# A change to a kernel

A Trainium2 kernel in Tile. Each change is traced through the code before it is run; then its result is given, and at the end why.

## The inputs

From the reference program:

~~~python
kernel_name = 'mk_cond_seq_d2_seqx_r4_95e627'
~~~

The reference program's inputs, by name, type and shape:

~~~text
x: float32 [4, 512, 288]
cond_1152: float32 [4, 288]
L0_cond_w_adaln: float32 [288, 1728]
L0_cond_b_adaln: float32 [1728]
L0_cond_w_qkv: float32 [288, 864]
L0_cond_b_qkv: float32 [864]
L0_cond_w_proj: float32 [288, 288]
L0_cond_b_proj: float32 [288]
L0_cond_w_gate: float32 [288, 4]
L0_cond_w1: float32 [4, 288, 1152]
L0_cond_b1: float32 [4, 1152]
L0_cond_w2: float32 [4, 1152, 288]
L0_cond_b2: float32 [4, 288]
L1_cond_P: float32 [288, 64]
L1_cond_W: float32 [2016, 288]
L1_cond_b: float32 [2016]
~~~

## The kernel

This version passes the check below. Parts that the changes do not touch are left out, as marked.

~~~python
import math
from contextlib import ExitStack
import concourse.bass as bass
import concourse.tile as tile
from concourse import mybir
from concourse.bass import ds, ts
from concourse.masks import make_identity
from concourse._compat import with_exitstack
F32 = mybir.dt.float32
I32 = mybir.dt.int32
AF = mybir.ActivationFunctionType
ALU = mybir.AluOpType
AX = mybir.AxisListType
PSUM = bass.MemoryType.PSUM
DRAM = bass.MemoryType.DRAM
P = 128
# ... lines 17 to 19 left out
SQUARINGS_FAST = 6
SQUARINGS = 20
TAYLOR = 16
HALVES = 2
# ... lines 24 to 27 left out
THETA2 = 4.0
# ... lines 29 to 52 left out
):
    nc = tc.nc
    B, N, C = x.shape
    CC = C // 3
    NK = 3
    NT = N // P
    TT = B * NT
    NG = w_qk.shape[2] // P
    NH = NG * 4
    E, _, H = w1.shape
    NF = H // P
    D = pT.shape[0]
    NV = br.shape[0]
    SCALE = float(HD) ** -0.5
    const = ctx.enter_context(tc.tile_pool(name="const", bufs=1))
    big = ctx.enter_context(tc.tile_pool(name="big", bufs=1))
    ident = const.tile([P, P], F32, name="ident")
# ... lines 70 to 89 left out
    A = big.tile([D, B, D], F32, name="A")
# ... lines 91 to 123 left out
    with tc.tile_pool(name="ada", bufs=1) as ada, tc.tile_pool(
# ... lines 125 to 170 left out
    with tc.tile_pool(name="skew", bufs=1, side="right") as skew, tc.tile_pool(
        name="ps_sk", bufs=1, space=PSUM
    ) as ps_sk:
# ... lines 174 to 183 left out
            pa = ps_sk.tile([B, QV], F32, tag="pa", name=f"pa{i}")
# ... lines 185 to 191 left out
        at = 0
# ... lines 193 to 196 left out
        um = skew.tile([D, B, D], F32, name="um")
        for b in range(B):
            nc.sync.dma_start(out=um[:, b, :], in_=up[b : b + 1])
        pt = ps_sk.tile([D, B, D], F32, name="pt")
# ... lines 201 to 204 left out
    with ExitStack() as s1:
# ... lines 206 to 208 left out
        small = s1.enter_context(tc.tile_pool(name="small", bufs=4))
        ps_s = s1.enter_context(tc.tile_pool(name="ps_s", bufs=1, space=PSUM))
        ps_av = s1.enter_context(tc.tile_pool(name="ps_av", bufs=1, space=PSUM))
        ps_m = s1.enter_context(tc.tile_pool(name="ps_m", bufs=3, space=PSUM))
# ... lines 213 to 236 left out
        def layernorm_T(b, which, dst):
# ... lines 238 to 255 left out
            for k in range(NK):
                pt = ps_m.tile([P, N], F32, tag="m", name=f"pt{which}{b}{k}")
# ... lines 258 to 453 left out
        for t, pr in STEPS:
# ... lines 455 to 475 left out
    with ExitStack() as s2:
        rot = s2.enter_context(tc.tile_pool(name="rot", bufs=1))
        rs2 = s2.enter_context(tc.tile_pool(name="rs2", bufs=2))
        hp = s2.enter_context(tc.tile_pool(name="hp", bufs=2))
        accp = s2.enter_context(tc.tile_pool(name="accp", bufs=1))
        fin = s2.enter_context(tc.tile_pool(name="fin", bufs=1))
        dram = s2.enter_context(tc.tile_pool(name="dram", bufs=1, space=DRAM))
        wexp2 = s2.enter_context(tc.tile_pool(name="wexp2", bufs=2))
        ps_q = s2.enter_context(tc.tile_pool(name="ps_q", bufs=1, space=PSUM))
        ps_h = s2.enter_context(tc.tile_pool(name="ps_h", bufs=3, space=PSUM))
        ps_o = s2.enter_context(tc.tile_pool(name="ps_o", bufs=3, space=PSUM))
        ps_f = s2.enter_context(tc.tile_pool(name="ps_f", bufs=1, space=PSUM))
        weights2 = [expert_weights2(0), expert_weights2(1)]
        pt = rot.tile([D, C], F32, name="pt")
# ... lines 490 to 497 left out
        uT = rot.tile([D, C], F32, name="uT")
# ... lines 499 to 507 left out
        def reflect(m, w, k, name):
            pr = rs2.tile([D, C], F32, tag="pr", name=f"pr{name}")
# ... lines 510 to 515 left out
        for j in range(D):
# ... lines 517 to 531 left out
            sq = rs2.tile([D, C], F32, tag="sq", name=f"sq{j}")
# ... lines 533 to 557 left out
        fs = rot.tile([D, B], F32, name="fs")
        for b in range(B):
            sq = rs2.tile([D, C], F32, tag="sq", name=f"sqa{b}")
# ... lines 561 to 569 left out
        pf = ps_q.tile([D, 512], F32, tag="q", name="pf")
        nc.tensor.matmul(pf[:, :B], ones, fs, start=True, stop=True)
        need = rot.tile([D, SQUARINGS, B], F32, name="need")
        nc.vector.tensor_copy(fs, pf[:, :B])
        shrink = rot.tile([D, B], F32, name="shrink")
        nc.vector.memset(shrink, 1.0)
        for k in range(SQUARINGS):
# ... lines 577 to 579 left out
            fk = rs2.tile([D, B], F32, tag="fk", name=f"fk{k}")
# ... lines 581 to 585 left out
        An = rot.tile([D, B, D], F32, name="An")
        nc.vector.tensor_scalar_mul(An, A, -1.0)
        I4 = rot.tile([D, B, D], F32, name="I4")
        for b in range(B):
            nc.gpsimd.tensor_copy(I4[:, b, :], ident[:D, :D])
        XY = rot.tile([D, 2, B, D], F32, name="XY")
        X, Y = XY[:, 0], XY[:, 1]
# ... lines 593 to 600 left out
        pa = ps_q.tile([D, B, D], F32, tag="q", name="pxt")
# ... lines 602 to 604 left out
        for k in range(SQUARINGS):
# ... lines 606 to 613 left out
            for i in range(2):
                nc.vector.copy_predicated(
                    XY[:, i],
                    need[:, k, :].bitcast(I32).unsqueeze(2).to_broadcast([D, B, D]),
                    pa[:, i],
                )
        nc.vector.tensor_sub(X, X, I4)
        for c0 in range(D - G, -1, -G):
# ... lines 622 to 626 left out
            for i in range(G - 1, -1, -1):
                j = c0 + i
                reflect(uT[:, j:], wl[:, i, i:n], kap[:, j : j + 1], f"b{j}")
        UR = rot.tile([CC, NK, B, D], F32, name="UR")
        for k in range(NK):
            pa = ps_q.tile([P, B, D], F32, tag="q", name=f"pu{k}")
            nc.tensor.matmul(
                pa[:CC].rearrange("p b d -> p (b d)"),
                uT[:, ts(k, CC)],
                X.rearrange("p b d -> p (b d)"),
# ... lines 637 to 639 left out
            nc.vector.tensor_copy(UR[:, k], pa[:CC])
        acc = accp.tile([P, TT, C], F32, name="acc")
        for b in range(B):
            pc = ps_f.tile([P, N], F32, tag="f", name=f"pc{b}")
            for t in range(NT):
                nc.tensor.transpose(pc[:E, ts(t, P)], cw[:, b * NT + t, :], ident)
            cwT = fin.tile([E, N], F32, tag="cwT", name=f"cwT{b}")
# ... lines 647 to 686 left out
        def finish(b):
# ... lines 688 to 691 left out
            xT = fin.tile([CC, NK, N], F32, tag="xT", name=f"xT{b}")
            for k in range(NK):
                pt = ps_f.tile([P, N], F32, tag="f", name=f"pxT{b}{k}")
                for t in range(NT):
                    nc.tensor.transpose(
                        pt[:CC, ts(t, P)], xs[:, b * NT + t, ds(k * CC, CC)], ident
                    )
                nc.vector.tensor_copy(xT[:, k, :], pt[:CC, :])
            pz = ps_f.tile([P, N], F32, tag="f", name=f"pz{b}")
            for k in range(NK):
                nc.tensor.matmul(
                    pz[:D, :],
                    UR[:, k, b, :],
# ... lines 705 to 708 left out
            zT = fin.tile([D, N], F32, tag="zT", name=f"zT{b}")
            nc.scalar.copy(zT, pz[:D, :])
            for t in range(NT):
                po = ps_o.tile([P, C], F32, tag="o", name=f"py{b}{t}")
                nc.tensor.matmul(po, zT[:, ts(t, P)], uT, start=True, stop=True)
# ... lines 714 to 753 left out
):
    nc = tc.nc
    B, N, C = x.shape
    CC = C // 3
    NK = 3
    NT = N // P
    TT = B * NT
    NG = w_qk.shape[2] // P
    NH = NG * 4
    E, _, H = w1.shape
    NF = H // P
    D = pT.shape[0]
    NV = br.shape[0]
    SCALE = float(HD) ** -0.5
# ... lines 768 to 776 left out
        )
    )
    const = ctx.enter_context(tc.tile_pool(name="const", bufs=1))
    big = ctx.enter_context(tc.tile_pool(name="big", bufs=1))
    ident = const.tile([P, P], F32, name="ident")
    make_identity(nc, ident)
# ... lines 783 to 794 stand in the diff
    slots = [dram.tile([SLOTS, ROW], F32, name=f"slots{h}") for h in range(HALVES)]
    chosen = [
        dram.tile([B * N // HALVES * 2, C], F32, name=f"chosen{h}")
        for h in range(HALVES)
    ]
    brow = [const.tile([P, E + 1], I32, name=f"brow{h}") for h in range(HALVES)]
    b1r = const.tile([P, HALVES, E, NF], F32, name="b1r")
# ... lines 802 to 830 left out
    ps_m = ctx.enter_context(tc.tile_pool(name="ps_m", bufs=2, space=PSUM))
    third, banks = [], [0]
    def bank(shape, name):
        banks[0] += 1
        if third and banks[0] % 3 == 0:
            return third[0].tile(shape, F32, tag="n", name=name)
        return ps_m.tile(shape, F32, tag="m", name=name)
    rt = ctx.enter_context(tc.tile_pool(name="rt", bufs=1))
    small = ctx.enter_context(tc.tile_pool(name="small", bufs=4))
    rot = ctx.enter_context(tc.tile_pool(name="rot", bufs=1))
    rs2 = ctx.enter_context(tc.tile_pool(name="rs2", bufs=2))
    wp = rt.tile([P, NG, C], F32, name="wp")
    modrow = rt.tile([P, 2, B, C], F32, name="modrow")
    with ExitStack() as s1:
# ... lines 845 to 859 left out
        bqk = const.tile([P, 2, NG], F32, name="bqk")
# ... lines 861 to 867 left out
        wqk = wat.tile([CC, NK, 2, NG * P], F32, name="wqk")
# ... lines 869 to 886 left out
        pt = rot.tile([D, C], F32, name="pt")
        nc.sync.dma_start(out=pt, in_=pT)
# ... lines 889 to 900 left out
        def shift_scale():
            pm = bank([P, 2, NK, B], "pm")
            for i in range(2):
# ... lines 904 to 912 left out
                nc.vector.scalar_tensor_tensor(
                    modT[:, i],
                    pm[:CC, i],
                    float(i),
                    badT[:, i, :].unsqueeze(2).to_broadcast([CC, NK, B]),
# ... lines 918 to 936 left out
        nc.gpsimd.affine_select(
            out=below,
            in_=below,
            compare_op=ALU.is_gt,
# ... lines 941 to 945 left out
        every = const.tile([P, P], F32, name="every")
        nc.gpsimd.memset(every, 1.0)
        behind = const.tile([D, D], F32, name="behind")
        nc.gpsimd.memset(behind, 1.0)
        nc.gpsimd.affine_select(
            out=behind,
            in_=behind,
            compare_op=ALU.is_gt,
# ... lines 954 to 958 left out
        nc.gpsimd.memset(norms, 0.0)
        nextslot = const.tile([P, HALVES, E], F32, name="nextslot")
        lastslot = const.tile([P, HALVES, E], F32, name="lastslot")
# ... lines 962 to 965 left out
        for e in range(E):
            nc.gpsimd.memset(bounds[:, 0, :, e : e + 1], float(FIRST[e]))
            nc.gpsimd.memset(bounds[:, 1, :, e : e + 1], float(FIRST[e] + CAPS[e]))
            nc.gpsimd.memset(expert[:, :, e : e + 1], float(e))
            nc.gpsimd.memset(ranks[:, e, :], float(e))
            nc.gpsimd.memset(tie[:, e : e + 1], float(E - 1 - e))
        token2i = const.tile([P, TT // HALVES], I32, name="token2i")
        nc.gpsimd.iota(
            token2i, pattern=[[2 * P, TT // HALVES]], base=0, channel_multiplier=2
        )
        token2 = const.tile([P, TT // HALVES], F32, name="token2")
        nc.gpsimd.tensor_copy(token2, token2i)
        rank = const.tile([P, NT, E], F32, name="rank")
        for e in range(E):
            nc.gpsimd.memset(rank[:, :, e : e + 1], float(E - e))
# ... lines 981 to 1005 left out
        def modulate_T(b, which, xh, k, dst):
            pt = bank([P, N], f"pt{which}{b}{k}")
            for t in range(NT):
                nc.tensor.transpose(
                    pt[:CC, ts(t, P)], xh[:, t, ds(k * CC, CC)], ident
                )
            nc.scalar.activation(
                dst[:, k, :],
                pt[:CC, :],
# ... lines 1015 to 1018 left out
        def clear_slots():
            def clear(h, i):
                nc.gpsimd.dma_start(out=slots[h][ts(i, P), :], in_=empty)
            return [
                lambda h=h, i=i: clear(h, i)
                for h in range(HALVES)
# ... lines 1025 to 1027 left out
        def gate_vectors():
            rows = small.tile([P, C], F32, tag="og", name="wgrows", bufs=2)[:E]
            wgd = dram.tile([E, C], F32, name="wgd")
            def turn():
                pw = bank([P, N], "pwg")
                for k in range(NK):
                    nc.tensor.transpose(
                        pw[:E, ts(k, CC)], wgT[:, k, :], ident[:CC, :CC]
                    )
                nc.vector.tensor_copy(rows, pw[:E, :C])
# ... lines 1038 to 1044 left out
        def other_modulation():
# ... lines 1046 to 1048 left out
            def product():
                pr = bank([P, N], "pr")
                for k in range(NK):
                    for i in range(4):
                        nc.tensor.matmul(
                            pr[ts(i, HQ), :C],
                            scp[:, k, :],
                            wadb[:, k, ts(i, C)],
                            start=(k == 0),
                            stop=(k == NK - 1),
                        )
                nc.vector.tensor_add(rows, pr[:, :C], badr)
                one = rows[2 * HQ : 3 * HQ, :]
                nc.vector.tensor_scalar_add(one, one, 1.0)
            def spread():
                for i in range(4):
                    nc.gpsimd.dma_start(out=mdr[i], in_=rows[i * HQ : i * HQ + B, :])
                    nc.gpsimd.dma_start(out=to[i], in_=mdr[i].partition_broadcast(P))
            return [product, spread]
        def skew_matrices(between):
# ... lines 1069 to 1075 stand in the diff
            row = skew.tile([P, width], F32, name="row")
            def loads():
                for i in range(4):
                    nc.gpsimd.dma_start(
                        out=wr[:, :, ts(i, width)],
# ... lines 1081 to 1087 stand in the diff
                        out=brs[i * HQ : i * HQ + B, :],
                        in_=br[ts(i, width)].partition_broadcast(B),
                    )
            def product():
                pa = bank([P, N], "pa")
                for k in range(NK):
                    for i in range(4):
                        nc.tensor.matmul(
                            pa[ts(i, HQ), :width],
                            scp[:, k, :],
                            wr[:, k, ts(i, width)],
                            start=(k == 0),
                            stop=(k == NK - 1),
                        )
                nc.vector.tensor_add(row, pa[:, :width], brs)
            def stores(i, half):
                at, count = 0, 0
                for r in range(D - 1):
                    n = D - 1 - r
                    lo, hi = max(at, i * width), min(at + n, (i + 1) * width)
                    count += lo < hi
                    if lo < hi and count % 2 == half:
                        nc.sync.dma_start(
                            out=udr[r, :, ds(r + 1 + lo - at, hi - lo)],
                            in_=row[i * HQ : i * HQ + B, ds(lo - i * width, hi - lo)],
# ... lines 1113 to 1129 stand in the diff
            return (
                [loads]
                + between
                + [product]
                + [lambda i=i: stores(i // 2, i % 2) for i in range(8)]
                + [load]
                + idle * 2
                + [last]
            )
# ... lines 1139 to 1160 stand in the diff
                        0.5,
                        A[:, b, :],
                        ALU.mult,
                        ALU.mult,
                        accum_out=fs[:, b : b + 1],
# ... lines 1166 to 1194 stand in the diff
                    pw[:, i], product(f"pw{i}", An, pw[:, i - 1])
                )
            def horner(i):
                m = XY[:, i % 2]
                c = [1.0 / math.factorial(DEG * i + j) for j in range(DEG + 1)]
# ... lines 1200 to 1206 stand in the diff
                    )
                if top:
                    nc.vector.scalar_tensor_tensor(
                        m, pw[:, DEG - 1], c[DEG], m, ALU.mult, ALU.add
                    )
# ... lines 1212 to 1235 stand in the diff
                + [lambda i=i: power(i) for i in range(1, DEG)]
                + [lambda i=i: horner(i) for i in range(TAYLOR // DEG - 1, -1, -1)]
                + [turn]
                + [lambda k=k: square(k) for k in range(SQUARINGS_FAST)]
                + [last]
            )
        def triangular():
# ... lines 1243 to 1248 left out
            R = rot.tile([D, D], F32, name="R")
            Y = rot.tile([D, C], F32, name="Y")
            I = ident[:D, :D]
            def first():
# ... lines 1253 to 1257 left out
                nc.vector.tensor_reduce(
                    size, pt, AX.X, ALU.max, apply_absolute_value=True
# ... lines 1260 to 1262 left out
                nc.vector.tensor_scalar_mul(pt, pt, size)
            def reflect(m, w, k, rows, name):
                pr = rs2.tile([D, C], F32, tag="pr", name=f"pr{name}")
                u = rs2.tile([D, 1], F32, tag="u", name=f"u{name}")
                n = w.shape[-1]
                nc.vector.scalar_tensor_tensor(
                    pr[rows, :n], m, k, w, ALU.mult, ALU.mult, accum_out=u[rows, :]
# ... lines 1270 to 1273 left out
            def root2(s, t, u, tq):
                nc.vector.tensor_scalar(
                    u.bitcast(I32), t.bitcast(I32), 1, None, ALU.logical_shift_right
                )
                nc.vector.tensor_scalar(
                    s.bitcast(I32), u.bitcast(I32), 0x1EBD1DF5, None, ALU.add
# ... lines 1280 to 1284 left out
            def column(j):
# ... lines 1286 to 1290 left out
                for o in range(o0, D, HQ):
                    nc.vector.stream_shuffle(
                        wj[o : o + HQ, j:], pt[o0 : o0 + HQ, j:], [j % HQ] * HQ
                    )
                a, nsig = wjs[rows, j + 1 : j + 2], wjs[rows, j : j + 1]
                sq = rs2.tile([D, C], F32, tag="pr", name=f"sq{j}")
# ... lines 1297 to 1301 left out
                nc.vector.scalar_tensor_tensor(
                    sq[rows, : n - 1],
# ... lines 1304 to 1322 left out
                if j < D - 1:
                    nc.vector.tensor_mul(km, k, behind[rows, j : j + 1])
                    reflect(pt[rows, j:], wj[rows, j:], km, rows, f"f{j}")
            def ws():
# ... lines 1327 to 1330 left out
                nc.vector.tensor_add(tri, sns, pt[:, :D])
                nc.vector.tensor_mul(tri, tri, I)
                nc.vector.tensor_mul(pt[:, :D], pt[:, :D], below[:D, :D])
                nc.vector.tensor_add(pt[:, :D], pt[:, :D], tri)
            def turned():
                pa = bank([P, N], "pwt")
                for k in range(NK):
                    nc.tensor.transpose(pa[:CC, ts(k, D)], pt[:, ts(k, CC)], I)
                nc.scalar.copy(WT.rearrange("p k d -> p (k d)"), pa[:CC, : NK * D])
            def gram():
                pa = bank([P, N], "pg")
# ... lines 1342 to 1352 left out
                nc.vector.tensor_add(R, NN[:, 0], I)
            def other():
                pa = bank([P, N], "pnt")
                nc.tensor.transpose(pa[:D, :D], NN[:, 0], I)
                nc.vector.tensor_copy(NN[:, 1], pa[:D, :D])
            def power(i):
                if i > 1:
                    pr = bank([P, N], f"pR{i}")
                    nc.tensor.matmul(pr[:D, :D], NN[:, 1], R, start=True, stop=True)
                if i < 6:
                    pa = bank([P, N], f"pN{i}")
# ... lines 1364 to 1368 left out
                        NN.rearrange("p i d -> p (i d)"), pa[:D, : 2 * D]
                    )
                if i > 1:
                    nc.vector.tensor_add(R, R, pr[:D, :D])
            def half():
                pa = bank([P, N], "pY")
# ... lines 1375 to 1383 stand in the diff
                    rows = slice(i * D, (i + 1) * D)
                    nc.tensor.matmul(
                        pa[rows, :C], pt[:, :D], Y, start=True, stop=True
                    )
                    nc.vector.tensor_add(
                        uT[rows, :D], pa[rows, :D], ident[rows, rows]
                    )
                nc.vector.tensor_copy(uT[:, D:], pa[:, D:C])
# ... lines 1392 to 1398 left out
        def begin(b):
# ... lines 1400 to 1405 left out
            def values(t):
                pv = bank([P, C], f"pv{b}{t}")
# ... lines 1408 to 1426 left out
        def project(n):
            b, g = divmod(n, NG)
            qk = a2.tile([P, 2, N], F32, tag="qk", name=f"qk{n}")
            qks[n] = qk
            def product(i):
                hT = hTs[b]
                pq = bank([P, N], f"pq{n}{i}")
                for k in range(NK):
                    nc.tensor.matmul(
                        pq,
                        wqk[:, k, i, ts(g, P)],
                        hT[:, k, :],
                        start=(k == 0),
                        stop=(k == NK - 1),
                    )
                nc.scalar.activation(
                    qk[:, i, :], pq, AF.Identity, bias=bqk[:, i, g : g + 1]
                )
            return [lambda i=i: product(i) for i in range(2)]
# ... lines 1446 to 1463 left out
        def gather(n, t, es):
            b, g = divmod(n, NG)
# ... lines 1466 to 1475 left out
        def normalize(n):
            b, g = divmod(n, NG)
            if g == 0:
                oTs[b] = rt.tile([P, NG, N], F32, tag="oT", name=f"oT{b}")
# ... lines 1480 to 1490 left out
            def reciprocals():
                nc.vector.reciprocal(den[:, 1, :], den[:, 0, :])
                nc.vector.tensor_reduce(stat[:, :, n : n + 1], den, AX.X, ALU.add)
# ... lines 1494 to 1510 left out
        def merge(b):
            def tile_of(t):
                po = bank([P, C], f"po{b}{t}")
                for g in range(NG):
                    nc.tensor.matmul(
# ... lines 1516 to 1519 left out
                        stop=(g == NG - 1),
# ... lines 1521 to 1526 left out
        def route(b):
            xr = rt.tile([P, NT, ROW], F32, tag="xr", name=f"xr{b}", bufs=B // HALVES)
            parts = statistics(b, 1)
            def norm():
                xh = normalized(b, 1, *parts)
                for t in range(NT):
                    nc.gpsimd.tensor_tensor(
                        xh[:, t, :], xh[:, t, :], modrow[:, 1, b, :], ALU.mult
                    )
                    nc.gpsimd.tensor_tensor(
# ... lines 1537 to 1543 stand in the diff
        def scatter_next():
            if scatters:
                scatters.pop(0)()
        def choose(b, xr):
            h, b1 = divmod(b, BH)
            tiles = ds(b1 * NT, NT)
# ... lines 1550 to 1553 left out
                    small.tile([P, TH, E], F32, tag="both", name=f"both{h}", bufs=2),
                    small.tile([P, TH + 1, E], F32, tag="sums", name=f"sums{h}", bufs=2),
# ... lines 1556 to 1562 left out
            def logits(t):
                for e in range(E):
                    pr = small.tile([P, C], F32, tag="og", name=f"pl{b}{t}{e}", bufs=2)
                    nc.vector.scalar_tensor_tensor(
                        pr,
# ... lines 1568 to 1574 left out
            def weights_of():
                def top(i, eq):
                    m = small.tile([P, NT], F32, tag=f"m{i}", name=f"m{i}{b}")
                    nc.vector.tensor_reduce(m, lg, AX.X, ALU.max)
                    nc.vector.tensor_tensor(
                        eq, lg, m.unsqueeze(2).to_broadcast([P, NT, E]), ALU.is_equal
# ... lines 1581 to 1583 left out
                    nc.vector.tensor_reduce(first, eq, AX.X, ALU.max)
                    nc.vector.tensor_tensor(
                        eq, eq, first.unsqueeze(2).to_broadcast([P, NT, E]), ALU.is_equal
# ... lines 1587 to 1596 left out
            def choices():
# ... lines 1598 to 1602 left out
                nc.vector.tensor_tensor(
                    raw[:, tiles, 1, :],
                    k2,
                    token2[:, tiles].unsqueeze(2).to_broadcast([P, NT, E]),
                    ALU.add,
                )
            def gates_of():
# ... lines 1610 to 1616 left out
                nc.vector.tensor_tensor(
                    cb, k1, g1.unsqueeze(2).to_broadcast([P, NT, E]), ALU.mult
                )
                nc.vector.tensor_tensor(
                    kg, k2, g2.unsqueeze(2).to_broadcast([P, NT, E]), ALU.mult
                )
                nc.vector.tensor_add(cb, cb, kg)
            def ranks_of():
                pc = bank([P, N], f"pc{h}")
# ... lines 1626 to 1633 left out
                nc.tensor.matmul(
                    pc[:, : TH * E],
                    every,
# ... lines 1637 to 1640 left out
                nc.tensor.matmul(pn, every, sums[:, TH, :], start=True, stop=True)
# ... lines 1642 to 1648 left out
                nc.vector.scalar_tensor_tensor(
                    size, pos[:, TH, :], float(E), tie, ALU.mult, ALU.add
                )
                more = square("more")
                nc.vector.tensor_tensor(
                    more,
                    size.unsqueeze(1).to_broadcast([P, E, E]),
                    size.unsqueeze(2).to_broadcast([P, E, E]),
                    ALU.is_gt,
                )
                nc.vector.tensor_reduce(size, more, AX.X, ALU.add)
                has = square("has")
                nc.vector.tensor_tensor(
                    has, ranks, size.unsqueeze(1).to_broadcast([P, E, E]), ALU.is_equal
                )
                nc.vector.tensor_mul(more, has, expert)
                number = small.tile([P, E + 1], F32, tag="number", name=f"number{h}", bufs=1)
                nc.vector.tensor_reduce(number[:, :E], more, AX.X, ALU.add)
# ... lines 1667 to 1673 left out
                nc.vector.tensor_tensor(
                    ends_,
                    bounds,
                    has.rearrange("p r e -> p e r").unsqueeze(1).to_broadcast([P, 2, E, E]),
# ... lines 1678 to 1680 left out
                nc.vector.tensor_reduce(first_last, ends_, AX.X, ALU.add)
# ... lines 1682 to 1684 left out
            def by_rank():
                has = kept[2]
                of = small.tile([P, TH * 2, E, E], F32, tag="of", name=f"of{h}", bufs=1)
                nc.vector.tensor_tensor(
                    of,
                    raw.rearrange("p t k e -> p (t k) e")
                    .unsqueeze(2)
                    .to_broadcast([P, TH * 2, E, E]),
                    has.unsqueeze(1).to_broadcast([P, TH * 2, E, E]),
                    ALU.mult,
                )
                for i, xr_ in enumerate(xrs):
                    nc.vector.tensor_reduce(
# ... lines 1698 to 1701 left out
                        AX.X,
# ... lines 1703 to 1705 left out
                nc.vector.tensor_tensor(
                    bias,
                    b1s.rearrange("p e f -> p f e")
                    .unsqueeze(1)
# ... lines 1710 to 1780 left out
        def take_slots(i, xg):
# ... lines 1782 to 1792 left out
            def ends():
                for to, at in ((weight, 3 * P), (place, 3 * P + E)):
                    if r == 1:
                        nc.scalar.copy(to[:, : n - 1], xg[:, : n - 1, at + r])
                        for half in range(2):
                            part = ts(half, P // 2)
                            nc.scalar.copy(
                                to[part, n - 1 : n], xg[part, n - 1, at + r + half : at + r + half + 1]
                            )
                    else:
                        nc.scalar.copy(to[:, :n], xg[:, :n, at + r])
                if r == 2:
                    nc.scalar.copy(xgT[:, :, :64], shared[h][0])
            def transpose(t):
                pt = bank([P, NK, P], f"pt{i}{t}")
                for k in range(NK):
                    nc.tensor.transpose(pt[:, k, :], xg[:, t, ts(k, P)], ident)
                nc.scalar.copy(xgT[:, :, ds(t * P + (64 if r == 2 else 0), P)], pt)
                if r == 1 and t == n - 1:
                    nc.scalar.copy(shared[h][0], pt[:, :, 64:])
# ... lines 1813 to 1815 left out
        def skew():
# ... lines 1817 to 1825 left out
        def prefetch():
            wxs.append(
                ctx.enter_context(tc.tile_pool(name="wx", bufs=1, side="right"))
            )
        clears = clear_slots()
        def clear():
            for _ in range(HALVES * SLOTS // P // 4):
                clears.pop(0)()
        vectors = gate_vectors()
        beside = [lambda: None] + other_modulation() + [skew, prefetch]
# ... lines 1836 to 1871 left out
        for n in range(NN):
            b, g = divmod(n, NG)
            if g == 0:
                steps = {(i, t): [] for i in range(NG) for t in range(NT)}
                for i in range(NG):
# ... lines 1877 to 1931 left out
    with ExitStack() as s2:
# ... lines 1933 to 1940 left out
        fin = s2.enter_context(tc.tile_pool(name="fin", bufs=1))
        weights2 = [expert_weights2(0)]
        def second_bias(i, at):
            b2s = hp.tile([P, C], F32, tag="b2s", name=f"b2s{i}{at}", bufs=2)
            nc.gpsimd.indirect_dma_start(
                out=b2s,
                out_offset=None,
                in_=b2,
                in_offset=bass.IndirectOffsetOnAxis(
                    ap=brow[i // E][:, at : at + 1], axis=0
                ),
                bounds_check=E - 1,
                oob_is_err=False,
# ... lines 1954 to 1970 stand in the diff
            xgT = taken[i][2]
            w1s, w1r = weights[i]
            SB = CAPS[r] // NB
            hm = hp.tile([P, NF, CAPS[0]], F32, tag="hm", name=f"hm{i}", bufs=1)
            for f0 in range(0, NF, 2):
                phs = []
# ... lines 1977 to 2012 left out
        def outputs(i):
# ... lines 2014 to 2032 left out
            for t, weight, place, b2s, parts in tiles:
# ... lines 2034 to 2050 left out
                nc.gpsimd.indirect_dma_start(
# ... lines 2052 to 2057 left out
                    bounds_check=B * N // HALVES * 2 - 1,
# ... lines 2059 to 2061 left out
        def finish(pairs):
            st = {}
            def load(i):
                h, r = divmod(i, TT // HALVES // 2)
                yc = fin.tile([P, 2, 2, C], F32, tag="yc", name=f"yc{i}", bufs=2)
# ... lines 2067 to 2073 left out
            def add(i):
# ... lines 2075 to 2077 left out
                nc.vector.tensor_mul(
                    m, m, gates[:, 1, 2 * i // NT, :].unsqueeze(1).to_broadcast([P, 2, C])
                )
                nc.vector.tensor_add(xi, xi, m)
            def turn(i):
                xT = fin.tile([CC, NK, 2, P], F32, tag="xT", name=f"xT{i}", bufs=2)
                for j in range(2):
                    pt = bank([P, NK, P], f"pxT{i}{j}")
                    for k in range(NK):
                        nc.tensor.transpose(
                            pt[:CC, k, :], xs[:, 2 * i + j, ds(k * CC, CC)], ident
                        )
                    nc.scalar.copy(xT[:, :, j, :], pt[:CC])
                st[i] = xT
            def project_(i):
                pz = bank([P, P], f"pz{i}")
                for k in range(NK):
                    for j in range(2):
                        nc.tensor.matmul(
                            pz[ts(j, D), :],
                            UR[:, k, 2 * i // NT, :],
# ... lines 2099 to 2102 left out
                zT = fin.tile([P, P], F32, tag="zT", name=f"zT{i}", bufs=2)
                nc.scalar.copy(zT, pz)
                st[i] = zT
            def store(i):
                py = bank_pair(f"py{i}")
                for j in range(2):
                    nc.tensor.matmul(
                        py[:, j, :C],
                        st[i][ts(j, D), :],
                        uT[ts(j, D), :],
# ... lines 2113 to 2128 left out
        def all_fit():
            fit = fin.tile([P, 2, B * NG], F32, name="fit")
            for i, limit in enumerate((1.0e30, 1.0e20)):
                nc.vector.tensor_scalar(fit[:, i, :], stat[:, i, :], limit, None, ALU.is_lt)
            fits = fin.tile([P, 3], F32, name="fits")
            nc.vector.tensor_reduce(
                fits[:, 0:1], fit.rearrange("p i n -> p (i n)"), AX.X, ALU.add
            )
            room = fin.tile([P, HALVES, E], F32, name="room")
            nc.vector.tensor_tensor(
                room,
                nextslot,
                lastslot,
                ALU.is_le,
            )
# ... lines 2144 to 2150 stand in the diff
            nc.vector.tensor_reduce(fits[:, 2:3], small_, AX.X, ALU.add)
            nc.vector.tensor_add(fits[:, 0:1], fits[:, 0:1], fits[:, 1:2])
            nc.vector.tensor_add(fits[:, 0:1], fits[:, 0:1], fits[:, 2:3])
            pf = bank([P, N], "pfit")
            nc.tensor.matmul(
                pf[:1, :1], fits[:, 0:1], every[:, 0:1], start=True, stop=True
            )
# ... lines 2158 to 2164 stand in the diff
        hms, second = {}, {}
        half0 = finish(list(range(TT // HALVES // 2)))
        def last_routing():
            norm, l0, l1, top, choices, ratio, *picks = route(B - 1)
            rest[:0] = [column, norm, column, l0, l1, top, choices, ratio, column, *picks]
        ROUTING = 13
        rest = [*last_merge, last_routing] + [column] * (len(chain) - 4)
        ends = basis + [None, all_fit, subspace, None] + [lambda: next(half0, None)] * (TT // HALVES // 2 + 4)
        steps = HALVES * (E * NF + SLOTS // P)
        rest += [None] * (steps - ROUTING - len(rest) - len(ends)) + ends
        for i in range(HALVES * E):
            r = i % E
            second[i] = [second_bias(i, at) for at in ((r, E) if r == 2 else (r,))]
            for m, _ in enumerate(hidden(i)):
                if m == 1 and i + 1 < HALVES * E:
# ... lines 2180 to 2183 left out
            if i + 1 < HALVES * E:
# ... lines 2185 to 2187 left out
            for m, _ in enumerate(outputs(i)):
                if i + 1 < HALVES * E:
# ... lines 2190 to 2195 left out
            if i + 1 < HALVES * E:
# ... lines 2197 to 2200 left out
        for _ in finish(list(range(TT // HALVES // 2, TT // 2))):
            pass
def kernel_body(tc, *args):
    nc = tc.nc
    with tc.tile_pool(name="flagp", bufs=1) as flagp:
        flag = flagp.tile([1, 1], I32, name="flag")
# ... lines 2207 to 2230 left out
    C = 288
# ... lines 2232 to 2279 left out
~~~

## The check

Each version is built for the chip and then run in the instruction-level simulator with its race detector on. The run must end, and the outputs must be finite and agree with the reference within bounds. A version can fail by a data race, a semaphore race, a deadlock, NaN or inf, wrong values, a read of memory that it has not written, or a refusal by the build. The simulator fills memory that was never written with NaN and refuses most reads of bytes that still belong to an earlier tile. Tile gives a tile its slot at its first write; tiles of one tag take their slots in the order in which the code first writes them, while other ready work may be reordered; a deadlock over slots is found when the kernel is built.

## Change 1, to the kernel above

~~~diff
--- before.py
+++ after.py
@@ -783,12 +783,13 @@
     neghalf = const.tile([P, NT], F32, name="neghalf")
     nc.gpsimd.memset(neghalf, -0.5)
     xs = big.tile([P, TT, C], F32, name="xs")
-    A = big.tile([D, B, D], F32, name="A")
+    BH = B // 2
+    A = big.tile([2 * D, BH, D], F32, name="A")
     uT = big.tile([2 * D, C], F32, name="uT")
     UR = big.tile([CC, NK, B, D], F32, name="UR")
     stat = big.tile([P, 2, B * NG], F32, name="stat")
-    norms = big.tile([P, B + 1], F32, name="norms")
-    XY = big.tile([D, 2, B, D], F32, name="XY")
+    norms = big.tile([P, BH + 1], F32, name="norms")
+    XY = big.tile([2 * D, 2, BH, D], F32, name="XY")
     modT = big.tile([CC, 2, NK, B], F32, name="modT")
     gates = big.tile([P, 2, B, C], F32, name="gates")
     dram = ctx.enter_context(tc.tile_pool(name="dram", bufs=1, space=DRAM))
@@ -1069,7 +1070,7 @@
             width = NV // 4
             right.close()
             skew = right.enter_context(tc.tile_pool(name="skew", bufs=1, side="right"))
-            um = skew.tile([D, B, D], F32, name="um")
+            um = skew.tile([2 * D, BH, D], F32, name="um")
             udr = dram.tile([D, B, D], F32, name="udr")
             wr = skew.tile([CC, NK, NV], F32, name="wr")
             brs = skew.tile([P, width], F32, name="brs")
@@ -1081,7 +1082,10 @@
                         in_=wrT[:, ts(i, width)].rearrange("(k p) f -> p k f", p=CC),
                     )
                 nc.gpsimd.memset(um, 0.0)
-                nc.gpsimd.dma_start(out=udr, in_=um)
+                for h in range(2):
+                    nc.gpsimd.dma_start(
+                        out=udr[:, ts(h, BH), :], in_=um[ts(h, D), :, :]
+                    )
                 nc.gpsimd.memset(brs, 0.0)
                 for i in range(4):
                     nc.gpsimd.dma_start(
@@ -1113,17 +1117,24 @@
                         )
                     at += n
             def load():
-                nc.sync.dma_start(out=um, in_=udr)
+                for h in range(2):
+                    nc.sync.dma_start(out=um[ts(h, D), :, :], in_=udr[:, ts(h, BH), :])
             def last():
                 pt = bank([P, N], "ptA")
-                for b in range(B):
-                    nc.tensor.transpose(
-                        pt[:D, ts(b, D)], um[:, b, :], ident[:D, :D]
-                    )
+                for b in range(BH):
+                    for h in range(2):
+                        at = ts(h, D)
+                        nc.tensor.matmul(
+                            pt[at, ts(b, D)],
+                            um[at, b, :],
+                            ident[at, at],
+                            start=True,
+                            stop=True,
+                        )
                 nc.vector.tensor_sub(
                     A.rearrange("p b d -> p (b d)"),
                     um.rearrange("p b d -> p (b d)"),
-                    pt[:D, : B * D],
+                    pt[:, : BH * D],
                 )
                 right.close()
             idle = [lambda: None]
@@ -1139,22 +1150,24 @@
         def rotations():
             right.close()
             ep = right.enter_context(tc.tile_pool(name="ep", bufs=1, side="right"))
-            fs = ep.tile([D, B], F32, name="fs")
-            need = ep.tile([D, SQUARINGS_FAST, B], F32, name="need")
-            shrink = ep.tile([D, B], F32, name="shrink")
-            I4 = ep.tile([D, B, D], F32, name="I4")
-            pw = ep.tile([D, 4, B, D], F32, name="pw")
-            An = ep.tile([D, B, D], F32, name="An")
+            fs = ep.tile([P, BH], F32, name="fs")
+            need = ep.tile([P, SQUARINGS_FAST, BH], F32, name="need")
+            shrink = ep.tile([P, BH], F32, name="shrink")
+            I2 = ep.tile([P, BH, D], F32, name="I2")
+            pw = ep.tile([P, 4, BH, D], F32, name="pw")
+            An = ep.tile([P, BH, D], F32, name="An")
             X, Y = XY[:, 0], XY[:, 1]
             DEG = 4
             def flat(m):
                 return m.rearrange("p b d -> p (b d)")
             def norm():
-                nc.vector.tensor_copy(
-                    I4, ident[:D, :D].unsqueeze(1).to_broadcast([D, B, D])
-                )
-                for b in range(B):
-                    sq = ep.tile([D, C], F32, tag="pr", name=f"sqa{b}")
+                for h in range(2):
+                    at = ts(h, D)
+                    nc.vector.tensor_copy(
+                        I2[at], ident[at, at].unsqueeze(1).to_broadcast([D, BH, D])
+                    )
+                for b in range(BH):
+                    sq = ep.tile([P, C], F32, tag="pr", name=f"sqa{b}")
                     nc.vector.scalar_tensor_tensor(
                         sq[:, :D],
                         A[:, b, :],
@@ -1166,29 +1179,41 @@
                     )
             def levels():
                 pf = bank([P, N], "pf")
-                nc.tensor.matmul(pf[:D, :B], every[:D, :D], fs, start=True, stop=True)
-                nc.vector.tensor_copy(norms[:D, :B], pf[:D, :B])
+                for h in range(2):
+                    at = ts(h, D)
+                    nc.tensor.matmul(
+                        pf[at, :BH], every[at, at], fs[at, :], start=True, stop=True
+                    )
+                nc.vector.tensor_copy(norms[:, :BH], pf[:, :BH])
                 nc.vector.memset(shrink, 1.0)
                 for k in range(SQUARINGS_FAST):
                     nc.vector.tensor_scalar(
-                        need[:, k, :], norms[:D, :B], THETA2 * 4.0**k, None, ALU.is_gt
-                    )
-                    fk = ep.tile([D, B], F32, tag="fk", name=f"fk{k}")
+                        need[:, k, :], norms[:, :BH], THETA2 * 4.0**k, None, ALU.is_gt
+                    )
+                    fk = ep.tile([P, BH], F32, tag="fk", name=f"fk{k}")
                     nc.vector.tensor_scalar(
                         fk, need[:, k, :], -0.5, 1.0, ALU.mult, ALU.add
                     )
                     nc.vector.tensor_mul(shrink, shrink, fk)
                 nc.vector.tensor_tensor(
-                    pw[:, 0], A, shrink.unsqueeze(2).to_broadcast([D, B, D]), ALU.mult
+                    pw[:, 0], A, shrink.unsqueeze(2).to_broadcast([P, BH, D]), ALU.mult
                 )
                 nc.vector.tensor_scalar_mul(An, pw[:, 0], -1.0)
+            def each(out_, lhsT, rhs):
+                for b in range(BH):
+                    for h in range(2):
+                        at = ts(h, D)
+                        nc.tensor.matmul(
+                            out_[at, b, :],
+                            lhsT[at, b, :],
+                            rhs[at, b, :],
+                            start=True,
+                            stop=True,
+                        )
             def product(name, lhsT, rhs):
                 pa = bank([P, N], name=name)
-                pa = pa[:D, : B * D].rearrange("p (b d) -> p b d", b=B)
-                for b in range(B):
-                    nc.tensor.matmul(
-                        pa[:, b, :], lhsT[:, b, :], rhs[:, b, :], start=True, stop=True
-                    )
+                pa = pa[:, : BH * D].rearrange("p (b d) -> p b d", b=BH)
+                each(pa, lhsT, rhs)
                 return pa
             def power(i):
                 nc.vector.tensor_copy(
@@ -1200,7 +1225,7 @@
                 top = i == TAYLOR // DEG - 1
                 if not top:
                     pa = product(f"ph{i}", pw[:, DEG - 1], XY[:, (i + 1) % 2])
-                nc.vector.tensor_scalar_mul(m, I4, c[0])
+                nc.vector.tensor_scalar_mul(m, I2, c[0])
                 for j in range(1, DEG):
                     nc.vector.scalar_tensor_tensor(
                         m, pw[:, j - 1], c[j], m, ALU.mult, ALU.add
@@ -1212,24 +1237,19 @@
                 else:
                     nc.vector.tensor_add(m, pa, m)
             def turn():
-                pa = bank([P, N], "pxt")
-                for b in range(B):
-                    nc.tensor.transpose(pa[:D, ts(b, D)], X[:, b, :], ident[:D, :D])
-                nc.vector.tensor_copy(flat(Y), pa[:D, : B * D])
+                nc.vector.tensor_copy(Y, product("pxt", X, I2))
             def square(k):
-                pa = bank([D, 2, B, D], f"psq{k}")
-                for b in range(B):
-                    nc.tensor.matmul(
-                        pa[:, 0, b, :], Y[:, b, :], X[:, b, :], start=True, stop=True
-                    )
-                    nc.tensor.matmul(
-                        pa[:, 1, b, :], X[:, b, :], Y[:, b, :], start=True, stop=True
-                    )
-                mask = need[:, k, :].bitcast(I32).unsqueeze(2).to_broadcast([D, B, D])
+                pa = bank([P, 2, BH, D], f"psq{k}")
+                mask = need[:, k, :].bitcast(I32).unsqueeze(2).to_broadcast([P, BH, D])
+                each(pa[:, 0], Y, X)
+                more = k + 1 < SQUARINGS_FAST
+                if more:
+                    each(pa[:, 1], X, Y)
                 nc.vector.copy_predicated(X, mask, pa[:, 0])
-                nc.vector.copy_predicated(Y, mask, pa[:, 1])
+                if more:
+                    nc.vector.copy_predicated(Y, mask, pa[:, 1])
             def last():
-                nc.vector.tensor_sub(X, X, I4)
+                nc.vector.tensor_sub(X, X, I2)
                 right.close()
             return (
                 [norm, levels]
@@ -1375,9 +1395,9 @@
                 nc.tensor.matmul(pa[:D, :C], R, pt, start=True, stop=True)
                 nc.vector.tensor_scalar_mul(Y, pa[:D, :C], kd)
                 nc.vector.tensor_reduce(
-                    norms[:D, B:], R, AX.X, ALU.max, apply_absolute_value=True
-                )
-                nc.vector.tensor_scalar_mul(norms[:D, B:], norms[:D, B:], 64.0)
+                    norms[:D, BH:], R, AX.X, ALU.max, apply_absolute_value=True
+                )
+                nc.vector.tensor_scalar_mul(norms[:D, BH:], norms[:D, BH:], 64.0)
             def whole():
                 pa = bank([P, N], "pU")
                 for i in range(2):
@@ -1537,7 +1557,6 @@
                         xr[:, t, :C], xh[:, t, :], modrow[:, 0, b, :], ALU.add
                     )
             return [norm] + choose(b, xr)
-        BH = B // HALVES
         TH = BH * NT
         halves = {}
         scatters = []
@@ -1954,17 +1973,19 @@
             )
             return b2s
         def subspace():
-            for k in range(NK):
-                pa = bank([P, N], f"pu{k}")
-                nc.tensor.matmul(
-                    pa[:CC, : B * D],
-                    uT[:D, ts(k, CC)],
-                    XY[:, 0].rearrange("p b d -> p (b d)"),
-                    start=True,
-                    stop=True,
-                )
+            for h in range(2):
+                pa = bank([P, N], f"pu{h}")
+                pa = pa[:CC, : NK * BH * D].rearrange("p (k n) -> p k n", k=NK)
+                for k in range(NK):
+                    nc.tensor.matmul(
+                        pa[:, k, :],
+                        uT[ts(h, D), ts(k, CC)],
+                        XY[ts(h, D), 0].rearrange("p b d -> p (b d)"),
+                        start=True,
+                        stop=True,
+                    )
                 nc.vector.tensor_copy(
-                    UR[:, k].rearrange("p b d -> p (b d)"), pa[:CC, : B * D]
+                    UR[:, :, ts(h, BH), :].rearrange("p k b d -> p k (b d)"), pa
                 )
         def hidden(i):
             h, r = divmod(i, E)
@@ -2144,7 +2165,7 @@
             nc.vector.tensor_reduce(
                 fits[:, 1:2], room.rearrange("p h e -> p (h e)"), AX.X, ALU.add
             )
-            small_ = fin.tile([P, B + 1], F32, name="small_")
+            small_ = fin.tile([P, BH + 1], F32, name="small_")
             nc.vector.tensor_scalar(
                 small_, norms, THETA2 * 4.0**SQUARINGS_FAST, None, ALU.is_le
             )
@@ -2158,7 +2179,7 @@
             nc.vector.tensor_scalar(
                 flag,
                 pf[:1, :1],
-                float(P * (2 * B * NG + HALVES * E + B + 1)) - 0.5,
+                float(P * (2 * B * NG + HALVES * E + BH + 1)) - 0.5,
                 None,
                 ALU.is_lt,
             )
~~~

### Trace

1. The hunks, in order.
- `big`: `BH = B // 2`; `A`, `XY` go to `2 * D` partitions and `BH` batches; `norms` to `[P, BH + 1]`.
- `um` becomes `[2 * D, BH, D]`; `udr` stays `[D, B, D]`.
- Zeroing of `udr`: two gpsimd DMAs, one per half.
- `load`: two sync DMAs. `last`: transposes become matmuls against `ident[at, at]` into one tile `ptA`, half h on partitions `ts(h, D)`.
- `rotations`: tiles go to `P` partitions; `I4` becomes `I2`, two copies.
- `levels`: two matmuls into `pf`; new helper `each`; `product` calls it.
- `horner`: `I2`.
- `turn`: `product("pxt", X, I2)`. `square`: `each` twice into `psq{k}`; the `Y` update is dropped at k = 5.
- `half`: column `BH:` of `norms`.
- `BH = B // HALVES` removed in the s1 block.
- `subspace`: one bank per h, k in the free dimension.
- `all_fit`: `small_` and the threshold use `BH + 1`.

2. Shapes. `whole` writes `pa[rows, :C]` with `rows = slice(i * D, (i + 1) * D)` for i in 0..1 and then copies `pa[:, D:C]` into `uT[:, D:]`, so 2D = P = 128 and D = 64. `I4` suggests B = 4, so BH = 2; `pt[:D, : B * D]` had to fit N columns. `NK * CC` = 288, CC = 96. The removed `BH = B // HALVES` equals `B // 2` since `HALVES = 2`, and the new name is in the enclosing function, visible to `choose` and `TH`.

3. DMAs on `udr`. `memset(um, 0.0)` covers all 128 partitions before both reads. h=0 writes `udr[:, 0:2, :]` from partitions 0-63, h=1 writes `udr[:, 2:4, :]` from 64-127: the whole of `udr`. `stores` writes `udr[r, :, ...]` unchanged. `load` returns batch 2h+b, row r, to partition 64h+r, slot b. `udr` is a Tile tile, so zeroing, stores and loads are ordered by its access history. Every byte read has a writer.

4. Values of `last` in skew. A matmul gives `lhsT.T @ rhs`, so `um[at, b, :]` against `ident[at, at]` gives the transpose; `ident[64:128, 64:128]` is a 64×64 identity. Writes: (b0,h0) partitions 0-63 columns 0-63; (b0,h1) 64-127, 0-63; (b1,h0) 0-63, 64-127; (b1,h1) 64-127, 64-127. `pt[:, :128]` is fully written. Each matmul has `start=True, stop=True`, so cleared bits lose no partial sum. The `tensor_sub` has one PSUM input, and all operands start at partition 0.

5. Bank collision in that loop? For h=0 the operands start at SBUF partition 0 (row tile 0), for h=1 at partition 64 (row tile 64). Both write the one tile `ptA`, one bank, back to back on TensorE. The Trainium skill, PSUM — Partial Sum Buffer, states that different row tiles may not access the same bank at the same time and that software must synchronise them; it also states that the measured collision is per bank × quadrant and that different quadrants of one bank ran clean for engine pairs. Here h=0 writes quadrants 0-1 and h=1 writes quadrants 2-3, so no bank × quadrant is shared between row tiles. The measured failure for two row tiles is for one bank × quadrant. The stricter vendor wording is per bank.

6. Which wording governs? Unchanged code holds the same geometry one way only. `other_modulation.product` and `project_` vary the output partitions with operands at row tile 0: column tiles only. `store` does vary row tiles, `st[i][ts(j, D), :]` with `uT[ts(j, D), :]`, and writes `py[:, j, :C]` of `bank_pair`, separate banks by its name, though there both writes span all 128 partitions and share quadrants. So no printed passing line has diagonal tiles (0,0) and (64,64) in one bank. Tile orders two TensorE instructions by queue only, and matmuls on different row groups run concurrently, starting about 4 ns apart, as the Trainium skill, TensorE: Matmul & The Clock Gate, states. The writes overlap in time; only the disjoint quadrants separate them. The same pattern recurs in `levels` (`pf[at, :BH]`) and in every `each`.

7. Within `each`, any shared quadrant across row tiles? Order is (b0,h0), (b0,h1), (b1,h0), (b1,h1). Row tile h always writes `out_[at, ...]` with the same `at`, so quadrants 0-1 receive only row tile 0 and quadrants 2-3 only row tile 64. In `square`, `psq{k}` is 2·2·64·4 = 1024 bytes per partition, one bank, and both `each` calls keep that pairing. At quadrant granularity there is no conflict.

8. `subspace`. h=0: `uT[0:64, ts(k, 96)]` against `XY[0:64, 0]`, 128 columns, output partitions 0-95, columns 128k to 128k+127, 384 fp32 = 1536 bytes, inside a bank. h=1 uses row tile 64 onto the same partitions 0-95, but in its own tile `pu1`: a different bank while both are live, or a reused slot ordered after the copy out of `pu0`. The matmuls within one h share one row tile. `uT[64:128]` is written by `whole` with the same matrix. `UR[:, :, ts(h, 2), :]` merges b and d with strides 64 and 1, which is contiguous, and places batch 2h+b as `project_` reads it.

9. `levels` and norms. The `accum_out=fs[:, b : b + 1]` loop runs b = 0, 1 over 128 partitions. `every[at, at]` sums only the 64 rows of half h, giving the norm of batch 2h+b. `pf[:, :2]` is written by both matmuls. Column 2 of `norms` is written on partitions 0-63 by `half`; 64-127 hold the `memset(norms, 0.0)`. The flag sum counts 128·(BH+1) ones from `small_`, matching the new threshold; all four batches are still tested.

10. VectorE operands. `I2[at]` from `ident[at, at]` has input and output at the same start partition, 0 or 64, 64 partitions long. All two-input operations in the hunks start at partition 0. `shrink`, `need`, `pw`, `An` are written over all partitions before their reads.

11. `turn` and `square`. `product("pxt", X, I2)` gives Xᵀ per batch. `each(pa[:, 0], Y, X)` gives X·X and `each(pa[:, 1], X, Y)` gives (X·X)ᵀ; all matmuls precede the predicated copies. At k = 5 `pa[:, 1]` is neither written nor read, and no printed line reads `Y` of `XY` afterwards. Lines of `norm`, `power` and `horner` between hunks act on whole tiles.

12. Slots and space. `subspace` calls `bank` twice instead of three times; each tile is drained by the copy that follows it, so no slot cycle arises. Per-partition sizes of `A`, `XY`, `um`, `pw`, `An` halve.

13. Weighing. Shapes, writers and values close. The riskiest new access is the pair of row tiles writing one bank in `last`, `levels` and `each`. It is closed by `out_[at, b, :]` sharing `at` with the operands, which keeps each quadrant to one row tile; the one new place where row tiles share partitions, `subspace`, takes a bank per h. If the check applies the row-tile rule per whole bank, a PSUM conflict appears at `ptA`. The measured granularity favours a pass.

Verdict before the run: it passes the check (chance of passing: 62 in 100).

### Result

The version passed the check. It also gave the right result on a Trainium2 chip.

## Why change 1 passed

A near version failed with a data race:

~~~text
PsumBankConflict: PSUM bank conflict (core 0): PE WRITE(pu0_6260) and the earlier PE WRITE(pu0_6260) both use PSUM bank 5, partitions 0-31, and nothing orders them: the earlier instruction is PE instruction #1740 and engine PE is only synchronized with PE instructions through #1724. PSUM collision: two Tensor Engine matmuls from different row tiles (stationary operands at SBUF partitions 0 and 64, tiling mode 64x128) write the same PSUM bank quadrant (partitions 0-95 and 0-95) without ordering. The PE array runs different row tiles of one tiling mode concurrently; on trn2 this is NRT error 1004 (PSUM_COLLISION) at 4 or more fp32 columns per matmul and silently wrong sums at 1-2 columns.
[cut]
~~~

From that version to this one:

~~~diff
--- before.py
+++ after.py
@@ -1974,9 +1974,10 @@
             return b2s
         def subspace():
-            for k in range(NK):
-                pa = bank([P, N], f"pu{k}")
-                for h in range(2):
+            for h in range(2):
+                pa = bank([P, N], f"pu{h}")
+                pa = pa[:CC, : NK * BH * D].rearrange("p (k n) -> p k n", k=NK)
+                for k in range(NK):
                     nc.tensor.matmul(
-                        pa[:CC, ts(h, BH * D)],
+                        pa[:, k, :],
                         uT[ts(h, D), ts(k, CC)],
                         XY[ts(h, D), 0].rearrange("p b d -> p (b d)"),
@@ -1985,5 +1986,5 @@
                     )
                 nc.vector.tensor_copy(
-                    UR[:, k].rearrange("p b d -> p (b d)"), pa[:CC, : B * D]
+                    UR[:, :, ts(h, BH), :].rearrange("p k b d -> p k (b d)"), pa
                 )
         def hidden(i):
~~~

The change stacks two halves of the batch on partitions 0-63 and 64-127, so matmuls now run on two row tiles. The deciding rule comes from the message and agrees with the Trainium skill, PSUM — Partial Sum Buffer: two unordered matmuls from different row tiles of one tiling mode must not write the same bank quadrant.

In `last`, `levels` and `each` the output carries the same `at` as the operands (`out_[at, b, :]`), so each quadrant of the bank receives one row tile only.

`subspace` has no such separation: both halves write `pa[:CC]`, partitions 0-95. The near version allocated `pu{k}` once per k and looped `for h in range(2)` inside, writing `pa[:CC, ts(h, BH * D)]` from `uT[ts(h, D), ts(k, CC)]`. That is the reported pair: two writes to `pu0_6260`, stationary operands at partitions 0 and 64, both on partitions 0-95 of bank 5. Disjoint columns did not help.

This version puts h outermost with `pa = bank([P, N], f"pu{h}")`. Each tile takes three matmuls from one row tile, `NK * BH * D` columns in all: 3 × 128 = 384 fp32 with B = 4. The other half has its own tile: another bank while both are live, or a slot reused after the `tensor_copy` into `UR`.

The same page also quotes a vendor wording per whole bank, stricter than the message; the chip run gave the right result with the shared banks.

The trace in hindsight. Step 8 decided it: both row tiles write partitions 0-95, kept apart by `pu{h}`. Step 7 closed `each`. Step 13 ranked the diagonal pairs as the riskiest access; the near version broke in `subspace`, which it named second.

The doubt of steps 5, 6 and 13, whole bank or bank quadrant, is settled for the checker: per quadrant.

Step 2 guessed B = 4 from a name. Step 6 read `bank_pair` by name only. Step 9 took the fill value of `every` and `norms` from printed memsets.

To carry over. When a change moves matmul operands to a second start partition such as 64, list the row tile, PSUM tile and output partitions of every matmul. Different row tiles of one tiling mode writing the same quadrants need separate PSUM banks or an ordering; disjoint columns of one bank do not separate them.
